# A change to a kernel

A Trainium2 kernel in raw Bass. Each change is traced through the code before it is run; then its result is given, and at the end why.

## The inputs

From the reference program:

~~~python
kernel_name = 'mk_perceiver_d4_seqx_r8_1d740d'
~~~

The reference program's inputs, by name, type and shape:

~~~text
x: float32 [8, 64, 256]
ctx_1024: float32 [8, 1601, 128]
mask_BxS2_bf1: bool [8, 1601]
L0_xattn_Wq: float32 [256, 2048]
L0_xattn_Wk: float32 [128, 2048]
L0_xattn_Wv: float32 [128, 2048]
L0_xattn_Wo: float32 [2048, 256]
L0_xattn_gq: float32 [128]
L0_xattn_gk: float32 [128]
L0_attn_w_aq: float32 [4, 4, 256, 128]
L0_attn_w_ak: float32 [4, 256, 128]
L0_attn_w_av: float32 [4, 256, 128]
L0_attn_w_ao: float32 [4, 4, 128, 256]
L0_ffn_gate_w: float32 [256, 32]
L0_ffn_wg: float32 [32, 256, 96]
L0_ffn_wu: float32 [32, 256, 96]
L0_ffn_wd: float32 [32, 96, 256]
L0_ffn_sg: float32 [256, 192]
L0_ffn_su: float32 [256, 192]
L0_ffn_sd: float32 [192, 256]
L1_xattn_Wq: float32 [256, 2048]
L1_xattn_Wk: float32 [128, 1024]
L1_xattn_Wv: float32 [128, 1024]
L1_xattn_Wo: float32 [2048, 256]
L1_attn_w_qkv: float32 [768, 256]
L1_attn_w_proj: float32 [256, 256]
L1_ffn_gate_w: float32 [1024, 256]
L1_ffn_gate_b: float32 [1024]
L1_ffn_val_w: float32 [1024, 256]
L1_ffn_val_b: float32 [1024]
L1_ffn_out_w: float32 [256, 1024]
L1_ffn_out_b: float32 [256]
L2_xattn_Wq: float32 [256, 256]
L2_xattn_bq: float32 [256]
L2_xattn_Wk: float32 [128, 256]
L2_xattn_bk: float32 [256]
L2_xattn_Wv: float32 [128, 256]
L2_xattn_bv: float32 [256]
L2_xattn_Wkv_dca: float32 [128, 512]
L2_xattn_bkv_dca: float32 [512]
L2_xattn_qn_w: float32 [16]
L2_xattn_qn_b: float32 [16]
L2_xattn_kn_w: float32 [16]
L2_xattn_kn_b: float32 [16]
L2_xattn_kn_dca_w: float32 [16]
L2_xattn_kn_dca_b: float32 [16]
L2_xattn_Wo: float32 [256, 256]
L2_xattn_bo: float32 [256]
L2_attn_attn_norm_w: float32 [256]
L2_attn_Wq: float32 [256, 256]
L2_attn_Wk: float32 [256, 256]
L2_attn_Wv: float32 [256, 256]
L2_attn_Wg: float32 [256, 256]
L2_attn_Wo: float32 [256, 256]
L2_attn_conv_wq: float32 [256, 4]
L2_attn_conv_wk: float32 [256, 4]
L2_attn_conv_wv: float32 [256, 4]
L2_attn_gnorm_w: float32 [32]
L2_attn_mlp_norm_w: float32 [256]
L2_attn_W_gate: float32 [256, 704]
L2_attn_W_down: float32 [352, 256]
L2_ffn_A: float32 [8, 64, 256]
L2_ffn_B: float32 [8, 256, 64]
L2_ffn_Wr: float32 [8, 256]
L2_ffn_br: float32 [8]
L3_xattn_Wq: float32 [256, 2048]
L3_xattn_Wk: float32 [128, 1024]
L3_xattn_Wv: float32 [128, 1024]
L3_xattn_Wo: float32 [2048, 256]
L3_attn_Q_w: float32 [16, 256, 128]
L3_attn_Q_b: float32 [16, 128]
L3_attn_K_w: float32 [16, 256, 128]
L3_attn_K_b: float32 [16, 128]
L3_attn_V_w: float32 [16, 256, 128]
L3_attn_V_b: float32 [16, 128]
L3_attn_O_w: float32 [16, 128, 256]
L3_attn_O_b: float32 [256]
L3_ffn_gate_w: float32 [256, 8]
L3_ffn_gate_b: float32 [8]
L3_ffn_expert_w: float32 [8, 256, 256]
L3_ffn_expert_b: float32 [8, 256]
~~~

## The kernel

This version passes the check below. Parts that the changes do not touch are left out, as marked.

~~~python
from contextlib import ExitStack, contextmanager
import numpy as np
import concourse.bass as bass
from concourse import mybir
SUBLAYERS = range(0, 12)
ALU = mybir.AluOpType
ACT = mybir.ActivationFunctionType
AX = mybir.AxisListType
F32 = mybir.dt.float32
BF16 = mybir.dt.bfloat16
U8 = mybir.dt.uint8
P = 128
BATCH, SEQ, DIM = 8, 64, 256
TOK = BATCH * SEQ
TILES = TOK // P
KD = DIM // P
HEADS, HD = 16, 128
CTX, CDIM = 1601, 128
QT = HEADS * SEQ // P
# ... lines 20 to 22 left out
def unique(name):
    SERIAL[0] += 1
    return f"{name}_{SERIAL[0]}"
# ... lines 26 to 33 left out
def stage(nc, *names):
    with ExitStack() as ctx:
        sems = {n: ctx.enter_context(nc.semaphore(unique(n))) for n in names}
        with nc.Block() as block:
            yield block, sems
        release_cleared()
        for s in sems.values():
            nc.sync.sem_clear(s)
        release_later(ctx)
@contextmanager
def fetch(nc, *pairs):
    with ExitStack() as ctx:
        arrived = ctx.enter_context(nc.semaphore(unique("arrived")))
        for dst, src in pairs:
            nc.sync.dma_start(dst, src).then_inc(arrived, 16)
        def fetched(engine):
            engine.wait_ge(arrived, 16 * len(pairs))
        yield fetched
        nc.sync.sem_clear(arrived)
        release_later(ctx)
# ... lines 54 to 57 left out
        self.engine, self.semaphore, self.count = engine, semaphore, 0
# ... lines 59 to 67 left out
def layernorm(nc, M, residual_in=None):
    with ExitStack() as ctx:
        stats = ctx.enter_context(nc.sbuf_tensor(unique("ln_stats"), [P, TILES, 6], F32))
        mv = ctx.enter_context(nc.sbuf_tensor(unique("ln_mv"), [P, TILES, 2], F32))
        rstd = ctx.enter_context(nc.sbuf_tensor(unique("ln_rstd"), [P, TILES], F32))
        var = ctx.enter_context(nc.sbuf_tensor(unique("ln_var"), [P, 2, TILES], F32))
        with stage(nc, "ln_step", "ln_var", "ln_root", "ln_ready", "ln_turned") as (block, S):
            @block.vector
            def _(dve):
# ... lines 77 to 85 left out
                step(nc.vector.reciprocal(rstd[:, :], rstd[:, :]))
                refine(nc, step, rstd[:, :], var[:, 0, :], var[:, 1, :])
                for t in range(TILES):
                    nc.vector.tensor_scalar(M.XN[:, t, :], M.X[:, t, :], mv[:, t, 0:1], rstd[:, t:t + 1],
                                            ALU.subtract, ALU.mult).then_inc(S["ln_ready"], 1)
            @block.tensor
            def _(pe):
                for t in range(TILES):
                    pe.wait_ge(S["ln_ready"], t + 1)
                    for k in range(KD):
                        last = nc.tensor.transpose(M.bank[k][:, t * P:(t + 1) * P],
                                                   M.XN[:, t, k * P:(k + 1) * P], M.ident[:, :])
                last.then_inc(S["ln_turned"], 1)
            @block.scalar
            def _(act):
                act.wait_ge(S["ln_var"], 1)
                nc.scalar.sqrt(rstd[:, :], var[:, 0, :]).then_inc(S["ln_root"], 1)
# ... lines 103 to 193 stand in the diff
    N = HG * SEQ
    main = CTX - 16 if dca else CTX
    tiles = [(lo, min(main, lo + P)) for lo in range(0, main, P)]
    NT = len(tiles)
    SPAN = U * NT
    NG = U * BATCH
    NI = NG * NT
    SUB, EXP, VAL = NT + 3, NT + 4, NT + 5
    RING, BANKS, KEYS = 20, 3, 3 if norm else 2
    V_BANKS, M_BANKS = ((3, 7), (5, 6)) if kind == "mask" else ((3,), (5,))
    T_BANK, X_BANK = 4, 6
    HALF = 2 * BANK
    LEAD = {"mask": 0, "rms": SPAN + 4, "dca": SPAN}[kind]
    BY_ACT = (2, 5, 8, 11) if norm else range(NT)
    PAIRS = [range(a, min(a + 2, NT)) for a in range(0, NT, 2)]
    with ExitStack() as ctx:
        def sb(name, shape, dt=F32):
            return ctx.enter_context(nc.sbuf_tensor(unique(name), shape, dt))
# ... lines 212 to 214 left out
        if not dca:
            rows = sb("ctx_rows", [P, 2, NT, CDIM])
        if kind == "mask":
            hidden8, hidden = sb("hidden8", [P, BATCH, NT], U8), sb("hidden", [P, BATCH, NT])
        if norm:
            wk, ksq = sb("wk_sb", [P, HEADS * HD]), sb("ksq", [P, 2, HALF])
            rk, var, aid = (sb(n, [P, 3, NT, HEADS]) for n in ("rk", "key_var", "key_aid"))
        if dca:
            wkv, brow, gain, pair = M.wkv, M.krow, M.key_gain, M.pair
# ... lines 224 to 227 left out
        SLOTS = 3 if norm else 1
        with stage(nc, "first_in", "keys_in0", "keys_in1", "keys_in2", "rows_in0", "rows_in1", "ready", "scored", "by_act",
# ... lines 230 to 265 left out
            def _(sp):
                if kind == "mask":
                    sp.dma_start(hidden8[:, :, :], A["mask_rows"]).then_inc(S["first_in"], 16)
                if norm:
                    sp.dma_start(wk[:, :], W["Wk"]).then_inc(S["first_in"], 16)
                for s in range(BATCH):
                    if s >= KEYS:
                        if dca:
                            sp.wait_ge(S["projected"], NT * (s - KEYS + 1))
# ... lines 275 to 282 left out
            def _(pe):
                def project_half(v, s, t, half, lo, hi, bank):
# ... lines 285 to 288 left out
                    if v >= 2:
                        pe.wait_ge(S["squared"], v - 1 if v <= LEAD else v)
# ... lines 291 to 294 left out
                    last.then_inc(S["projected"], 1)
                def project_keys(s, t):
# ... lines 297 to 304 left out
                    nc.tensor.matmul(M.bank[X_BANK + t % 2][0:hi - lo, :], ctxT[:, s % KEYS, lo:hi], wkv[:, :],
                                     start=True, stop=True).then_inc(S["projected"], 1)
# ... lines 307 to 318 left out
                for i in STEPS:
                    if i == 0 and norm:
                        pe.wait_ge(S["squared"], LEAD)
# ... lines 322 to 380 left out
                    if g is not None:
                        pe.wait_ge(S["summed"], NT * (g + 1))
# ... lines 383 to 401 left out
            def _(act):
                def square_half(v, s, t, half, lo, hi, bank):
                    act.wait_ge(S["projected"], v + 1)
# ... lines 405 to 432 left out
                for i in STEPS:
# ... lines 434 to 443 left out
                    if 0 <= i - EXP < NI:
# ... lines 445 to 447 left out
                        bias = hidden[0:m, s, t:t + 1] if kind == "mask" else 0.0
                        nc.scalar.activation(x, x, ACT.Exp, bias=bias, scale=scale).then_inc(S["exped"], 1)
                    s = key_stats(i, 3 if dca else 1)
                    if s is not None:
                        act.wait_ge(S["var_ready"], s + 1)
                        nc.scalar.sqrt(rk[:, s % SLOTS, :, :], var[:, s % SLOTS, :, :]).then_inc(S["root_ready"], 1)
                    if 0 <= i < NI and i % NT in BY_ACT:
                        g, s, t, lo, hi, m = at(i)
                        act.wait_ge(S["scored"], i + 1)
                        if i >= RING:
                            act.wait_ge(S["valued"], i - RING + 1)
                            act.wait_ge(S["summed"], i - RING + 1)
                        if norm:
                            act.wait_ge(S["scaled"], s + 1)
                            for h in range(HG):
                                q, k = slice(h * SEQ, (h + 1) * SEQ), HG * (g % U) + h
                                last = nc.scalar.activation(probs[0:m, i % RING, q], M.bank[i % BANKS][0:m, q], ACT.Identity,
                                                            scale=rk[0:m, s % SLOTS, t, k:k + 1])
                            last.then_inc(S["by_act"], 1)
                        else:
                            nc.scalar.copy(probs[0:m, i % RING, :], M.bank[i % BANKS][0:m, :]).then_inc(S["by_act"], 1)
# ... lines 469 to 477 left out
            def _(dve):
                step = Chain(dve, S["step"])
                def reduce_half(v, s, t, half, lo, hi, bank):
                    dve.wait_ge(S["squared"], v + 1)
# ... lines 482 to 484 left out
                def bias_keys(s, t):
                    m = tiles[t][1] - tiles[t][0]
                    dve.wait_ge(S["projected"], NT * s + t + 1)
# ... lines 488 to 491 left out
                def reduce_keys(s, t):
                    m, n = tiles[t][1] - tiles[t][0], NT * s + t
                    dve.wait_ge(S["squared"], n + 1)
                    nc.vector.tensor_reduce(var[0:m, 0, t, :], ksq[0:m, n % 2, :].rearrange("p (h d) -> p h d", d=16),
                                            AX.X, ALU.add).then_inc(S["reduced"], 1)
                def mean_square(s):
                    y, width, eps = var[:, s % SLOTS, :, :], (HD if norm else 16), (1e-5 if norm else 1e-6)
                    dve.wait_ge(S["reduced"], (SPAN if norm else NT) * (s + 1))
                    nc.vector.tensor_scalar(y, y, 1.0 / width, eps, ALU.mult, ALU.add).then_inc(S["var_ready"], 1)
                def inverse_root(s):
                    y, v, x = (z[:, s % SLOTS, :, :] for z in (rk, var, aid))
                    dve.wait_ge(S["root_ready"], s + 1)
# ... lines 504 to 507 left out
                    nc.vector.tensor_tensor(y, y, x, ALU.mult).then_inc(S["scaled"], 1)
# ... lines 509 to 515 left out
                for i in STEPS:
# ... lines 517 to 523 left out
                    if 0 <= i < NI:
                        g, s, t, lo, hi, m = at(i)
                        x, bank, kept = top[0:m, g % 2, :], M.bank[i % BANKS][0:m, :], probs[0:m, i % RING, :]
                        if t not in BY_ACT:
                            dve.wait_ge(S["scored"], i + 1)
                            if i >= RING:
                                dve.wait_ge(S["valued"], i - RING + 1)
                                dve.wait_ge(S["summed"], i - RING + 1)
                            dve.wait_ge(S["scaled"], s + 1)
# ... lines 533 to 569 left out
                    if g is not None:
                        z = rest[:, g % 2, :]
                        dve.wait_ge(S["sum_turned"], g + 1)
                        nc.vector.tensor_reduce(z, turned, AX.X, ALU.add).then_inc(S["sum_ready"], 1)
                        if kind == "mask":
                            dve.wait_ge(S["sum_ready"], g + 1)
                            nc.vector.tensor_scalar(z, z, 1e-30, None, ALU.max).then_inc(S["sum_clamped"], 1)
                            dve.wait_ge(S["sum_clamped"], g + 1)
                        else:
                            dve.wait_ge(S["sum_ready"], g + 1)
# ... lines 580 to 584 left out
                        else:
                            nc.vector.reciprocal(z, z).then_inc(S["rest_ready"], 1)
# ... lines 587 to 600 left out
            def _(pool):
                def scale_keys(s, n):
                    pool.wait_ge(S["scaled"], s + 1)
# ... lines 604 to 608 left out
                for i in STEPS:
                    if 0 <= i - VAL < NI:
# ... lines 611 to 614 left out
                        if t == 0:
                            if g >= 2:
                                pool.wait_ge(S["sum_turned"], g - 1)
                            nc.gpsimd.tensor_copy(a, x).then_inc(S["summed"], 1)
                        else:
                            pool.wait_ge(S["summed"], j)
                            nc.gpsimd.tensor_tensor(a, a, x, ALU.add).then_inc(S["summed"], 1)
                    if key_pair(i, NT + 4):
                        scale_keys(*key_pair(i, NT + 4))
def heads_out(nc, M, wv, wo, kv_heads, fetched):
    with ExitStack() as ctx:
        def sb(name, shape, dt=F32):
            return ctx.enter_context(nc.sbuf_tensor(unique(name), shape, dt))
        oT = sb("oT", [P, 2, TOK])
        with stage(nc, "o_ready", "o_copied", "o_used", "sum_ready") as (block, S):
            @block.tensor
            def _(pe):
                fetched(pe)
                for h in range(HEADS + 1):
                    if h < HEADS:
                        if h >= 2:
                            pe.wait_ge(S["o_copied"], h - 1)
                        v = h * kv_heads // HEADS
                        nc.tensor.matmul(M.bank[h % 2], wv[:, v * HD:(v + 1) * HD], M.QT[:, :, h, :],
# ... lines 639 to 644 left out
                        last.then_inc(S["o_used"], 1)
            @block.scalar
            def _(act):
                for h in range(HEADS):
                    act.wait_ge(S["o_ready"], h + 1)
                    if h >= 2:
                        act.wait_ge(S["o_used"], h - 1)
                    nc.scalar.copy(oT[:, h % 2, :], M.bank[h % 2]).then_inc(S["o_copied"], 1)
            @block.vector
            def _(dve):
                dve.wait_ge(S["o_used"], HEADS)
                for t in range(TILES):
                    nc.vector.tensor_tensor(M.X[:, t, :], M.X[:, t, :], M.bank[2 + t][:, 0:DIM], ALU.add)
def cross_attention(nc, M, A, layer, kind):
    W = {n[len(layer) + 1:]: a for n, a in A.items() if n.startswith(layer + "_")}
# ... lines 660 to 666 stand in the diff
            context_columns(nc, M, A, kind, HD ** -0.5, W)
            heads_out(nc, M, wv, wo, kv_heads, fetched)
def products(nc, M, loads, items, fetched=None):
    NB = 4
    rank = []
    seen = {"act": 0, "dve": 0}
    for _, _, engine, _ in items:
        seen[engine] += 1
        rank.append(seen[engine])
    with stage(nc, "loaded", "product", "act_out", "dve_out", "act_step", "dve_step") as (block, S):
        out = {"act": S["act_out"], "dve": S["dve_out"]}
        @block.sync
        def _(sp):
            for dst, src in loads:
                sp.dma_start(dst, src).then_inc(S["loaded"], 16)
        @block.tensor
        def _(pe):
            if loads:
                pe.wait_ge(S["loaded"], 16 * len(loads))
            if fetched:
                fetched(pe)
            for n, (pairs, cols, engine, _) in enumerate(items):
                if n >= NB:
                    pe.wait_ge(out[items[n - NB][2]], rank[n - NB])
                for i, (lhsT, rhs) in enumerate(pairs):
                    rows = lhsT.shape[-1] if len(lhsT.shape) == 2 else P
# ... lines 693 to 695 left out
        def take(engine, me, step):
            if loads:
                engine.wait_ge(S["loaded"], 16 * len(loads))
            if fetched:
                fetched(engine)
# ... lines 701 to 707 left out
        def _(act):
            take(act, "act", Chain(act, S["act_step"]))
        @block.vector
        def _(dve):
            take(dve, "dve", Chain(dve, S["dve_step"]))
# ... lines 713 to 716 left out
def turn(nc, M, src, dst, width, bf=None):
    chunks = (width + P - 1) // P
    psum = M.bank if bf is None else M.bank16
    ident = M.ident if bf is None else M.ident16
    with stage(nc, "turned", "copied") as (block, S):
        @block.tensor
        def _(pe):
            for c in range(chunks):
                m = min(P, width - c * P)
                if c >= 4:
                    pe.wait_ge(S["copied"], c - 3)
                for t in range(TILES):
                    last = nc.tensor.transpose(psum[c % 4][0:m, t * P:(t + 1) * P],
                                               src[:, t, c * P:c * P + m], ident[:, :])
                last.then_inc(S["turned"], 1)
        @block.scalar
        def _(act):
            for c in range(chunks):
                m = min(P, width - c * P)
                act.wait_ge(S["turned"], c + 1)
                nc.scalar.copy(dst[0:m, c, :], psum[c % 4][0:m, 0:TOK]).then_inc(S["copied"], 1)
def spread_row(nc, dst, src, n):
    return dst, src.rearrange("(o d) -> o d", o=1).broadcast_to([P, n])
def rmsnorm(nc, M, src, dst, gain, width, eps):
    G = TILES * DIM // width
    with nc.sbuf_tensor(unique("square"), [P, TILES, DIM], F32) as sq, \
            nc.sbuf_tensor(unique("mean_square"), [P, 3, G], F32) as sums, \
# ... lines 744 to 746 left out
        ms, root, scratch = (sums[:, i, :] for i in range(3))
        @block.vector
        def _(dve):
# ... lines 750 to 752 left out
            nc.vector.tensor_scalar(ms, ms, 1.0 / width, eps, ALU.mult, ALU.add).then_inc(S["ms_ready"], 1)
            dve.wait_ge(S["root_ready"], 1)
# ... lines 755 to 762 left out
        def _(act):
            act.wait_ge(S["ms_ready"], 1)
            nc.scalar.sqrt(root, ms).then_inc(S["root_ready"], 1)
def silu(nc, x, scratch):
    with stage(nc, "tanh_ready", "step") as (block, S):
        @block.scalar
        def _(act):
            nc.scalar.activation(scratch, x, ACT.Tanh, scale=0.5).then_inc(S["tanh_ready"], 1)
        @block.vector
        def _(dve):
            step = Chain(dve, S["step"])
            dve.wait_ge(S["tanh_ready"], 1)
            step(nc.vector.tensor_scalar(scratch, scratch, 0.5, 0.5, ALU.mult, ALU.add))
            nc.vector.tensor_tensor(x, x, scratch, ALU.mult)
# ... lines 777 to 789 left out
def block_queries(nc, M, A, src, heads, dh):
    per = P // dh
    with nc.sbuf_tensor(unique("block_mask"), [P, per], F32) as mask:
        with stage(nc, "loaded") as (block, S):
            @block.sync
            def _(sp):
                sp.dma_start(mask[:, :], A[f"c_block{dh}"]).then_inc(S["loaded"], 16)
            @block.vector
            def _(dve):
                dve.wait_ge(S["loaded"], 16)
                for h in range(heads):
                    nc.vector.tensor_scalar(M.QT[:, h, :], src[:, h // per, :], mask[:, h % per:h % per + 1], None, ALU.mult)
def local_attention(nc, M, A, heads, dh, keys, values, keep, bias, decay, scale):
    units = [(t, g) for t in range(TILES) for g in range(heads // 4)]
    wide = dh == HD
    with ExitStack() as ctx:
        def sb(name, shape, dt=F32):
            return ctx.enter_context(nc.sbuf_tensor(unique(name), shape, dt))
# ... lines 808 to 813 left out
        with stage(nc, "loaded", "step", "s_ready", "s_read", "max_ready", "exp_ready", "p_ready", "turned",
                   "pT_ready", "o_ready", "o_copied") as (block, S):
            loads = [(table[:, 1, :], A[bias])] if bias else []
# ... lines 817 to 821 left out
            def _(sp):
                for dst, src in loads:
                    sp.dma_start(dst, src).then_inc(S["loaded"], 16)
# ... lines 825 to 865 left out
            def _(act):
                for u in range(len(units) + 2):
                    if u < len(units) and not decay:
                        act.wait_ge(S["max_ready"], u + 1)
                        for j in range(4):
                            nc.scalar.activation(s[:, u % 2, j, :], s[:, u % 2, j, :], ACT.Exp, bias=mx[:, u % 2, j:j + 1],
                                                 scale=scale, accum_out=tot[:, u % 2, j:j + 1]).then_inc(S["exp_ready"], 1)
# ... lines 873 to 935 left out
def wide_attention(nc, M, A, layer, kv, wq_src, wk_src, wv_src, wo_src, rotary, replace, rows=None, then=None):
    GROUPS, UNITS = 4, 16
    KV = kv // GROUPS
    scale = HD ** -0.5
    with ExitStack() as ctx:
        def sb(name, shape, dt=F32):
            return ctx.enter_context(nc.sbuf_tensor(unique(name), shape, dt))
        wq, wo = sb("w_q", [P, GROUPS, KD, 4 * HD]), sb("w_o", [P, HEADS, DIM])
        wk, wv = sb("w_k", [P, GROUPS, KD, KV * HD]), sb("w_v", [P, GROUPS, KD, KV * HD])
        QT, KT, V = sb("QT", [P, 2, 4, TOK]), sb("KT", [P, 2, KV, TOK]), sb("V", [P, 2, TILES, KV * HD])
# ... lines 946 to 990 left out
        with stage(nc, "projected", "act_took", "dve_took", "rotated", "s_ready", "s_read", "max_ready", "exp_ready", "p_ready",
                   "turned", "pT_ready", "o_ready", "o_copied", "out_ready", "added", "wo_in", "step") as (block, S):
            @block.sync
            def _(sp):
                load_group(1)
                sp.dma_start(wo[:, :, :], wo_src).then_inc(S["wo_in"], 16)
                for g in range(2, GROUPS):
                    load_group(g)
                if then:
                    then()
                sp.wait_ge(S["wo_in"], 16)
# ... lines 1002 to 1004 left out
            def _(pe):
                def project(x):
# ... lines 1007 to 1099 left out
            def _(act):
                def take(x):
# ... lines 1102 to 1109 left out
                    else:
# ... lines 1111 to 1113 left out
                        if rows:
                            last = nc.scalar.activation(dst, M.bank[c % 2], ACT.Identity,
                                                        bias=qk_bias[:, "qk".index(what), h:h + 1], scale=1.0)
# ... lines 1117 to 1119 left out
                def expose(u):
                    act.wait_ge(S["max_ready"], u + 1)
                    for j in range(4):
                        last = nc.scalar.activation(s[:, u % 2, j, :], s[:, u % 2, j, :], ACT.Exp, bias=mx[:, u % 2, j:j + 1],
                                                    scale=scale, accum_out=tot[:, u % 2, j:j + 1])
# ... lines 1125 to 1225 left out
def attention_L0(nc, M, A, then=None):
# ... lines 1227 to 1234 left out
def attention_L1(nc, M, A):
    H, D = 16, 16
    with ExitStack() as ctx:
        def sb(name, shape):
            return ctx.enter_context(nc.sbuf_tensor(unique(name), shape, F32))
# ... lines 1240 to 1247 left out
        fetched = ctx.enter_context(fetch(nc, (w[:, :, :], chunked(A["L1_attn_w_qkvT"])),
# ... lines 1249 to 1277 left out
            def _(act):
                act.wait_ge(S["diff"], 1)
                nc.scalar.activation(heads, heads, ACT.Exp, scale=D ** -0.5).then_inc(S["exped"], 1)
            @block.sync
            def _(sp):
                for t in range(TILES):
                    sp.wait_ge(S["o_ready"], t + 1)
                    for half in range(2):
                        sp.dma_start(A["scratch"][2 * t + half].rearrange("h n d -> n h d"),
                                     O[half * SEQ:(half + 1) * SEQ, t, :, :]).then_inc(S["scattered"], 16)
                sp.wait_ge(S["scattered"], 16 * BATCH)
                sp.dma_start(Y[:, :, :], A["scratch"].rearrange("b h n d -> (b h n d)").rearrange(
                    "(t p c) -> p t c", p=P, c=DIM)).then_inc(S["gathered"], 16)
                sp.wait_ge(S["gathered"], 16)
# ... lines 1292 to 1295 left out
    W = {n[8:]: a for n, a in A.items() if n.startswith("L2_attn_")}
    with ExitStack() as ctx:
        def sb(name, shape):
            return ctx.enter_context(nc.sbuf_tensor(unique(name), shape, F32))
        gain = sb("gain", [P, 2, DIM])
# ... lines 1301 to 1306 left out
        loads = [(w[:, :, i, :], chunked(W[n])) for i, n in enumerate(("Wq", "Wk", "Wv", "Wg"))]
# ... lines 1308 to 1311 left out
        fetched = ctx.enter_context(fetch(nc, *loads))
# ... lines 1313 to 1319 left out
            def _(dve):
                fetched_gains(dve)
# ... lines 1322 to 1324 left out
        M.O, M.V = sb("O", [P, TILES, DIM]), sb("V", [P, TILES, DIM])
# ... lines 1326 to 1352 left out
                def _(pe):
                    for t in range(TILES):
                        for c in range(KD):
                            last = nc.tensor.transpose(M.bank[t // 2][:, (t % 2) * DIM + c * P:(t % 2) * DIM + (c + 1) * P],
                                                       vT[:, c, t * P:(t + 1) * P], M.ident[:, :])
                    last.then_inc(S["turned"], 1)
                @block.scalar
                def _(act):
                    act.wait_ge(S["turned"], 1)
                    nc.scalar.copy(M.V[:, :, :].rearrange("p t d -> p (t d)"),
                                   M.psum[:, 0:2, :].rearrange("p a b -> p (a b)"))
# ... lines 1364 to 1368 left out
            def _(dve):
                nc.vector.tensor_tensor(xr[:, :, :], xr[:, :, :], gate[:, :, :], ALU.mult)
# ... lines 1371 to 1398 left out
def last_rows(nc, M, QN, ctxl, wkv, rowp, gain, heads8, four, own, vbias):
    with ExitStack() as ctx:
        def sb(name, shape):
            return ctx.enter_context(nc.sbuf_tensor(unique(name), shape, F32))
        kd, sq, st = sb("last_keys", [P, DIM]), sb("last_squares", [P, DIM]), sb("last_stat", [P, 3, HEADS])
# ... lines 1404 to 1406 left out
        with stage(nc, "repeated", "keys_out", "vals_out", "step", "var_ready", "root_ready", "keys_ready", "keys_turned", "keysT_ready",
# ... lines 1408 to 1442 left out
            def _(act):
# ... lines 1444 to 1446 left out
                nc.scalar.activation(kT[:, :, :].rearrange("p c k -> p (c k)"), M.bank[5][:, 0:KD * P], ACT.Identity,
                                     bias=gain[:, 1:2], scale=gain[:, 0:1]).then_inc(S["keysT_ready"], 1)
# ... lines 1449 to 1500 left out
def cross_attention_L2(nc, M, A):
    D = 16
    W = {n[9:]: a for n, a in A.items() if n.startswith("L2_xattn_")}
    with ExitStack() as ctx:
        def sb(name, shape, where=ctx):
            return where.enter_context(nc.sbuf_tensor(unique(name), shape, F32))
        M.QT = sb("QT", [P, BATCH, HEADS, SEQ])
        M.OT = M.XNT
        M.wkv, M.krow = sb("wkv", [P, 2 * DIM]), sb("krow", [P, DIM])
        M.key_gain, M.pair = sb("key_gain", [P, 2]), sb("pair", [P, 32])
        wo, row = sb("wo", [P, KD, DIM]), sb("bo", [P, DIM])
        with ExitStack() as early:
            QN = sb("QN", [P, KD, TOK], early)
            q, sq = (sb(n, [P, TILES, DIM], early) for n in ("q", "sq"))
# ... lines 1515 to 1524 left out
            loads = [(w[:, :, :], chunked(W["Wq"])), spread_row(nc, qrow[:, :], W["bq"], DIM),
# ... lines 1526 to 1531 left out
            fetched = early.enter_context(fetch(nc, *loads))
# ... lines 1533 to 1559 left out
                def _(act):
                    act.wait_ge(S["var_ready"], 1)
                    nc.scalar.sqrt(st[:, 1, :], st[:, 1, :]).then_inc(S["root_ready"], 1)
            turn(nc, M, q, QN, DIM)
            with stage(nc, "copied") as (block, S):
                def spread(c, h):
                    return M.QT[:, :, 8 * c + h, :], QN[:, c, :].rearrange("p (b q) -> p b q", b=BATCH), heads8[:, h:h + 1]
                @block.vector
                def _(dve):
                    for h in range(8):
                        dst, src, keep = spread(0, h)
                        nc.vector.tensor_scalar(dst, src, keep, None, ALU.mult)
                @block.scalar
                def _(act):
                    for h in range(8):
                        dst, src, keep = spread(1, h)
                        nc.scalar.activation(dst, src, ACT.Copy, scale=keep)
# ... lines 1577 to 1587 left out
def choose(nc, M, lower, fetched, logits, chosen, E, K):
    with ExitStack() as ctx:
        def sb(name, shape):
            return ctx.enter_context(nc.sbuf_tensor(unique(name), shape, F32))
        before, same = sb("before", [P, E, E]), sb("same", [P, E, E])
# ... lines 1593 to 1606 left out
class ExpertWeights:
    E, F = 32, 96
    def __init__(self, nc, A, ctx, semaphores):
        E, F = self.E, self.F
        self.nc, self.A = nc, A
        def sb(name, shape):
            return ctx.enter_context(nc.sbuf_tensor(unique(name), shape, F32))
# ... lines 1614 to 1621 left out
    def issue(self):
        E, F, A = self.E, self.F, self.A
# ... lines 1624 to 1640 left out
def ffn_L0(nc, M, A, W):
    E, F, K = 32, 96, 6
    BLOCKS = 9
    N = TILES * BLOCKS
    with ExitStack() as ctx:
        def sb(name, shape):
            return ctx.enter_context(nc.sbuf_tensor(unique(name), shape, F32))
        score, mix, tot, chosen = sb("score", [P, TILES, E]), sb("mix", [P, TILES, E]), sb("tot", [P, TILES]), sb("chosen", [P, TILES, E])
        before, same = sb("before", [P, E, E]), sb("same", [P, E, E])
# ... lines 1650 to 1655 left out
        with stage(nc, "logits", "sigmoids", "gated", "upped", "tanhed", "shaped", "formed", "weighed", "turned", "kept", "downed",
                   "added", "step") as (block, S):
            @block.tensor
            def _(pe):
                def project(n):
                    t, b = divmod(n, BLOCKS)
                    m = width(n)
                    for w, base, done in ((W.gate, 0, S["gated"]), (W.up, 2, S["upped"])):
                        if n >= 2:
                            pe.wait_ge(S["formed"], n - 1)
                        for k in range(KD):
                            last = nc.tensor.matmul(M.bank[base + n % 2][:, 0:m], M.XNT[:, k, t * P:(t + 1) * P],
                                                    w[:, k, 4 * F * b:4 * F * b + m], start=k == 0, stop=k == KD - 1)
                        last.then_inc(done, 1)
# ... lines 1670 to 1703 left out
            def _(act):
                act.wait_ge(S["logits"], 1)
                nc.scalar.activation(score[:, :, :], M.bank[4][:, 0:TILES * E].rearrange("p (t e) -> p t e", t=TILES), ACT.Tanh,
                                     scale=0.5).then_inc(S["sigmoids"], 1)
                for n in range(N + 1):
                    if n < N:
# ... lines 1710 to 1712 left out
                        nc.scalar.activation(tanh[:, n % 2, 0:width(n)], M.bank[n % 2][:, 0:width(n)], ACT.Tanh,
                                             scale=0.5).then_inc(S["tanhed"], 1)
# ... lines 1715 to 1771 left out
def attention_and_experts_L0(nc, M, A):
    with ExitStack() as ctx, ExitStack() as semaphores:
        W = ExpertWeights(nc, A, ctx, semaphores)
# ... lines 1775 to 1778 left out
def quantise(nc, M, x, q, back, width):
    with nc.sbuf_tensor(unique("level"), [P, TILES], F32) as level, \
            nc.sbuf_tensor(unique("scaled"), [P, TILES, width], F32) as y, stage(nc, "step") as (block, S):
# ... lines 1782 to 1795 left out
def ternary(nc, M, wT, w16, level, chunks, width, fetched=None):
    n = P * chunks * width
    with nc.sbuf_tensor(unique("w_sum"), [P, 2], F32) as s, \
            nc.sbuf_tensor(unique("w_part"), [P, chunks * width // 64], F32) as part, \
            stage(nc, "step", "summed", "total") as (block, S):
        @block.vector
        def _(dve):
# ... lines 1803 to 1807 left out
            nc.vector.tensor_reduce(s[:, 0:1], part[:, :], AX.X, ALU.add).then_inc(S["summed"], 1)
# ... lines 1809 to 1816 left out
        def _(pe):
            pe.wait_ge(S["summed"], 1)
            nc.tensor.matmul(M.bank[0][:, 0:1], M.ones[:, :], s[:, 0:1], start=True, stop=True).then_inc(S["total"], 1)
def ffn_L1(nc, M, A):
    HID = 4 * DIM
    with ExitStack() as ctx:
        def sb(name, shape, dt=F32):
            return ctx.enter_context(nc.sbuf_tensor(unique(name), shape, dt))
# ... lines 1825 to 1829 left out
        fetched = ctx.enter_context(fetch(
# ... lines 1831 to 1838 left out
        turn(nc, M, q, qT, DIM, bf=True)
# ... lines 1840 to 1842 left out
            def _(dve):
                for i in range(2):
                    nc.vector.tensor_scalar(s[:, i, :], back[:, :], level[:, i:i + 1], None, ALU.mult)
        def scaled(i, t, lo):
# ... lines 1847 to 1852 left out
        with nc.sbuf_tensor(unique("tanh"), [P, TILES, HID], F32) as tanh:
# ... lines 1854 to 1856 left out
            def _(dve):
                nc.vector.tensor_tensor(gv[0][:, :, :], gv[0][:, :, :], gv[1][:, :, :], ALU.mult)
        h16, hT = sb("h16", [P, TILES, HID], BF16), sb("hT", [P, 8, TOK], BF16)
        quantise(nc, M, gv[0], h16, back, HID)
        turn(nc, M, h16, hT, HID, bf=True)
        with stage(nc, "step") as (block, S):
            @block.vector
            def _(dve):
                nc.vector.tensor_scalar(s[:, 2, :], back[:, :], level[:, 2:3], None, ALU.mult)
# ... lines 1866 to 1871 left out
def ffn_L2(nc, M, A):
    E, R = 8, 64
    with ExitStack() as ctx:
        def sb(name, shape):
            return ctx.enter_context(nc.sbuf_tensor(unique(name), shape, F32))
# ... lines 1877 to 1885 left out
        fetched = ctx.enter_context(fetch(
# ... lines 1887 to 1892 left out
            def _(dve):
                step = Chain(dve, S["step"])
                step(nc.vector.tensor_reduce(red[:, 0, :], logits[:, :, :], AX.X, ALU.max))
                nc.vector.tensor_tensor(ex[:, :, :], logits[:, :, :], red[:, 0, :].unsqueeze(2).broadcast_to([P, TILES, E]),
                                        ALU.subtract).then_inc(S["diff"], 1)
                dve.wait_ge(S["exped"], 1)
                step(nc.vector.tensor_reduce(red[:, 1, :], ex[:, :, :], AX.X, ALU.add))
                step(nc.vector.reciprocal(red[:, 1, :], red[:, 1, :]))
                step(nc.vector.tensor_scalar(red[:, 1, :], red[:, 1, :], 1.0 / R, None, ALU.mult))
                nc.vector.tensor_tensor(chosen[:, :, :], chosen[:, :, :], red[:, 1, :].unsqueeze(2).broadcast_to([P, TILES, E]), ALU.mult)
            @block.scalar
            def _(act):
                act.wait_ge(S["diff"], 1)
                nc.scalar.activation(ex[:, :, :], ex[:, :, :], ACT.Exp).then_inc(S["exped"], 1)
# ... lines 1907 to 1913 left out
def ffn_L3(nc, M, A):
    E = 8
    with ExitStack() as ctx:
        def sb(name, shape):
            return ctx.enter_context(nc.sbuf_tensor(unique(name), shape, F32))
# ... lines 1919 to 1926 left out
        loads = [spread_row(nc, brow[:, :], A["L3_ffn_expert_b"].rearrange("e d -> (e d)"), E * DIM)]
# ... lines 1928 to 1930 left out
        fetched = ctx.enter_context(fetch(nc, *loads))
# ... lines 1932 to 1936 left out
            def _(dve):
                nc.vector.tensor_scalar(chosen[:, :, :], chosen[:, :, :], 0.5, None, ALU.mult)
# ... lines 1939 to 1948 left out
def build(nc, A, out):
    with ExitStack() as ctx:
        def sb(name, shape, dt=F32):
            return ctx.enter_context(nc.sbuf_tensor(unique(name), shape, dt))
        M = Memory()
        M.nc = nc
        M.X, M.XN, M.XNT = sb("X", [P, TILES, DIM]), sb("XN", [P, TILES, DIM]), sb("XNT", [P, KD, TOK])
        M.ident, M.ident16 = sb("ident", [P, P]), sb("ident16", [P, P], BF16)
        M.ones, M.eps = sb("ones", [P, P]), sb("eps", [P, 1])
        M.psum = ctx.enter_context(nc.psum_tensor("psum", [P, 8, BANK], F32))
        M.bank = [M.psum[:, i, :] for i in range(8)]
        M.bank16 = [b.bitcast(BF16) for b in M.bank]
        x_rows = A["x"].rearrange("b s d -> (b s) d").rearrange("(t p) d -> p t d", p=P)
        out_rows = out.rearrange("b s d -> (b s) d").rearrange("(t p) d -> p t d", p=P)
        with stage(nc, "loaded") as (block, S):
            @block.sync
            def _(sp):
                sp.dma_start(M.X[:, :, :], x_rows).then_inc(S["loaded"], 16)
                sp.dma_start(M.ident[:, :], A["c_ident"]).then_inc(S["loaded"], 16)
                sp.wait_ge(S["loaded"], 32)
            @block.vector
            def _(dve):
                dve.wait_ge(S["loaded"], 32)
                nc.vector.tensor_copy(M.ident16[:, :], M.ident[:, :])
                nc.vector.memset(M.ones[:, :], 1.0)
                nc.vector.memset(M.eps[:, :], 1e-5)
        for n in SUBLAYERS:
            SUB[n](nc, M, A)
        with stage(nc, "stored") as (block, S):
            @block.sync
            def _(sp):
                sp.dma_start(out_rows, M.X[:, :, :]).then_inc(S["stored"], 16)
                sp.wait_ge(S["stored"], 16)
SUB = [
    lambda nc, M, A: cross_attention(nc, M, A, "L0_xattn", "rms"), attention_and_experts_L0, lambda nc, M, A: None,
    lambda nc, M, A: cross_attention(nc, M, A, "L1_xattn", "mask"), attention_L1, ffn_L1,
    cross_attention_L2, attention_L2, ffn_L2,
    lambda nc, M, A: cross_attention(nc, M, A, "L3_xattn", "mask"), attention_L3, ffn_L3,
]
def constants():
    row = np.arange(P)
    f32 = np.float32
    sel = (np.arange(HEADS)[:, None, None] == 2 * np.arange(QT)[None, :, None] + (row // SEQ)[None, None, :])
    same = row[:, None] // SEQ == row[None, :] // SEQ
    later = row[None, :] > row[:, None]
    C = {"c_ident": np.eye(P, dtype=f32), "c_sel": sel.astype(f32),
         "c_causal": np.where(same & ~later, 0.0, NEG).astype(f32),
# ... lines 1996 to 2001 stand in the diff
    for d in (16, 32):
        C[f"c_block{d}"] = (row[:, None] // d == np.arange(P // d)[None, :]).astype(f32)
    pos = (np.arange(TOK) % SEQ).astype(f32)
    for d in (128, 32):
        half = d // 2
        if d == 128:
            freq = np.power(f32(10000.0), -np.arange(half, dtype=f32) / f32(half)).astype(f32)
        else:
            freq = (f32(1.0) / np.power(f32(10000.0), np.arange(0, d, 2, dtype=f32) / f32(d))).astype(f32)
        angle = (freq[row % half][:, None] * pos[None, :]).astype(f32).astype(np.float64)
        C[f"c_cs{d}"] = np.stack([np.cos(angle), np.sin(angle)], 1).astype(f32)
        rot = np.zeros((P, P), f32)
        for m in range(P):
            low = m % d < half
            rot[m + half if low else m - half, m] = -1.0 if low else 1.0
        C[f"c_rot{d}"] = rot
    gamma = 1.0 - np.exp2(-5.0 - np.arange(8))
    diff = row[:, None] % SEQ - row[None, :] % SEQ
    dec = np.where((same & ~later)[:, None, :], gamma[None, :, None] ** np.maximum(diff, 0)[:, None, :], 0.0)
    C["c_decay"] = (dec * 32 ** -0.5).astype(f32)
    for e in (8, 32):
        C[f"c_lower{e}"] = np.tril(np.ones((e, e), f32), -1).reshape(-1)
    return C
def kernel(**inputs):
# ... lines 2026 to 2028 left out
    laid = {n: np.ascontiguousarray(a) for n, a in inputs.items()}
    laid["mask_BxS2_bf1"] = laid["mask_BxS2_bf1"].view(np.uint8)
    for n in ("L0_xattn", "L1_xattn", "L3_xattn"):
        w = laid[n + "_Wk"]
        laid[n + "_WkT"] = np.ascontiguousarray(w.reshape(CDIM, -1, HD).transpose(2, 1, 0))
    for n in ("L1_attn_w_qkv", "L1_attn_w_proj", "L3_attn_Q_b", "L3_attn_K_b", "L1_ffn_gate_w", "L1_ffn_val_w",
              "L1_ffn_out_w", "L2_ffn_Wr"):
        laid[n + "T"] = np.ascontiguousarray(laid[n].T)
    laid["L2_ffn_AT"] = np.ascontiguousarray(laid["L2_ffn_A"].reshape(-1, DIM).T)
    laid["L2_ffn_BT"] = np.ascontiguousarray(laid["L2_ffn_B"].transpose(0, 2, 1).reshape(-1, DIM))
    for n, v in (("key", "kn"), ("last", "kn_dca")):
        laid[f"L2_{n}_gain"] = np.ascontiguousarray(
            np.stack([np.tile(laid[f"L2_xattn_{v}_{c}"], P // 16) for c in "wb"], 1))
    for n in ("W", "b"):
        both = np.concatenate([laid[f"L2_xattn_{n}k"], laid[f"L2_xattn_{n}v"]], -1).reshape(-1, HEADS, 2, 16)
        both = both.transpose(0, 2, 1, 3).reshape(-1, 2 * DIM)
# ... lines 2045 to 2047 left out
    ctx = laid["ctx_1024"]
# ... lines 2049 to 2057 left out
    arrays, A = {}, {}
    for n, a in laid.items():
        arrays["in_" + n] = a
        A[n] = nc.dram_tensor("in_" + n, a.shape, mybir.dt.from_np(a.dtype), kind="ExternalInput").ap()
    A["scratch"] = nc.dram_tensor("scratch", (BATCH, HEADS, SEQ, 16), F32, kind="Internal").ap()
# ... lines 2063 to 2066 left out
~~~

## The check

Each version is built for the chip and then run in the instruction-level simulator with its race detector on. The run must end, and the outputs must be finite and agree with the reference within bounds. A version can fail by a data race, a semaphore race, a deadlock, NaN or inf, wrong values, a read of memory that it has not written, or a refusal by the build. The simulator fills memory that was never written with NaN and refuses most reads of bytes that still belong to an earlier tile. The race detector takes semaphore waits and drains, with what follows from them, as order. Queue order serves between TensorE's matmuls and transposes, except in the row-tile case below; on another engine it does not order a compute instruction's write after an earlier compute instruction's read, whatever the distance. It also counts as data races, when nothing orders them, two engines on one PSUM bank and 32-partition quadrant, reads included; two matmuls from different row tiles of one tiling mode into one bank and quadrant; and two Pool instructions in which different Q7 cores both read or both write the same 16 partitions, the cores being counted from each operand's start partition. A wait on an engine's compute instruction covers its earlier compute instructions. Most reads of SBUF or PSUM bytes last written under another tensor's name are refused, padding included.

## Change 1, to the kernel above

~~~diff
--- before.py
+++ after.py
@@ -103,91 +103,140 @@
                 act.wait_ge(S["ln_turned"], 1)
                 for k in range(KD):
                     nc.scalar.copy(M.XNT[:, k, :], M.bank[k][:, :])
-def head_queries(nc, M, A, Wq, WkT, kv_heads, g_q=None, g_k=None):
-    norm = g_q is not None
+def head_queries(nc, M, A, Wq, WkT, kv_heads):
     with ExitStack() as ctx:
         def sb(name, shape, dt=F32):
             return ctx.enter_context(nc.sbuf_tensor(unique(name), shape, dt))
         wq = sb("wq_sb", [P, KD, HEADS * HD])
         wkT = sb("wkT_sb", [P, kv_heads, CDIM])
-        g = sb("gain", [P, 4])
         q = sb("q_head", [P, 2, TOK])
-        sq = sb("q_square", [P, 2, TOK])
-        root = sb("q_root", [P, 2, TOK])
-        loads = [(wq[:, :, :], Wq.rearrange("(k p) f -> p k f", p=P)), (wkT[:, :, :], WkT)]
-        if norm:
-            loads += [(g[:, 0:1], g_q.rearrange("(p o) -> p o", o=1)), (g[:, 1:2], g_k.rearrange("(p o) -> p o", o=1))]
-        fetched = ctx.enter_context(fetch(nc, *loads))
+        fetched = ctx.enter_context(fetch(nc, (wq[:, :, :], Wq.rearrange("(k p) f -> p k f", p=P)), (wkT[:, :, :], WkT)))
         layernorm(nc, M)
-        with stage(nc, "step", "q_ready", "q_read", "sq_ready", "sum_ready", "root_ready", "qn_ready", "out_ready",
-                   "out_copied") as (block, S):
+        with stage(nc, "q_ready", "q_read", "out_ready", "out_copied") as (block, S):
+            @block.tensor
+            def _(pe):
+                fetched(pe)
+                for n in range(HEADS + 2):
+                    if n < HEADS:
+                        if n >= 2:
+                            pe.wait_ge(S["q_read"], n - 1)
+                        for k in range(KD):
+                            last = nc.tensor.matmul(M.bank[n % 2], wq[:, k, n * HD:(n + 1) * HD], M.XNT[:, k, :],
+                                                    start=k == 0, stop=k == KD - 1)
+                        last.then_inc(S["q_ready"], 1)
+                    if n >= 2:
+                        h = n - 2
+                        pe.wait_ge(S["q_read"], h + 1)
+                        if h >= 2:
+                            pe.wait_ge(S["out_copied"], h - 1)
+                        nc.tensor.matmul(M.bank[4 + h % 2], wkT[:, h * kv_heads // HEADS, :], q[:, h % 2, :],
+                                         start=True, stop=True).then_inc(S["out_ready"], 1)
+            @block.scalar
+            def _(act):
+                for h in range(HEADS):
+                    act.wait_ge(S["out_ready"], h + 1)
+                    nc.scalar.copy(M.QT[:, :, h, :], M.bank[4 + h % 2].rearrange(
+                        "p (b q) -> p b q", b=BATCH)).then_inc(S["out_copied"], 1)
+            @block.vector
+            def _(dve):
+                for h in range(HEADS):
+                    dve.wait_ge(S["q_ready"], h + 1)
+                    if h >= 2:
+                        dve.wait_ge(S["out_ready"], h - 1)
+                    nc.vector.tensor_copy(q[:, h % 2, :], M.bank[h % 2]).then_inc(S["q_read"], 1)
+def normalised_queries(nc, M, A, Wq, WkT, g_q, g_k):
+    BATCHES = HEADS // 4
+    with ExitStack() as ctx:
+        def sb(name, shape):
+            return ctx.enter_context(nc.sbuf_tensor(unique(name), shape, F32))
+        wq, wkT, pick = sb("wq_sb", [P, KD, HEADS * HD]), sb("wkT_sb", [P, HEADS, CDIM]), sb("row_pick", [P, 4, P])
+        g, q, sq, root = sb("gain", [P, 4]), sb("q_head", [P, 2, TOK]), sb("q_square", [P, 8, TOK]), sb("q_root", [P, 2, TOK])
+        fetched = ctx.enter_context(fetch(
+            nc, (wq[:, :, :], Wq.rearrange("(k p) f -> p k f", p=P)), (wkT[:, :, :], WkT), (pick[:, :, :], A["c_row_pick"]),
+            (g[:, 0:1], g_q.rearrange("(p o) -> p o", o=1)), (g[:, 1:2], g_k.rearrange("(p o) -> p o", o=1))))
+        layernorm(nc, M)
+        with stage(nc, "step", "projected", "q_ready", "squared", "summed", "rooted", "inverted", "folded", "kept", "spread",
+                   "scaled") as (block, S):
             @block.tensor
             def _(pe):
                 def project(h):
                     if h >= 2:
-                        pe.wait_ge(S["q_read"], h - 1)
+                        pe.wait_ge(S["q_ready"], h - 1)
+                        pe.wait_ge(S["squared"], h - 1)
                     for k in range(KD):
                         last = nc.tensor.matmul(M.bank[h % 2], wq[:, k, h * HD:(h + 1) * HD], M.XNT[:, k, :],
                                                 start=k == 0, stop=k == KD - 1)
-                    last.then_inc(S["q_ready"], 1)
-                def squares(h):
-                    pe.wait_ge(S["sq_ready"], h + 1)
-                    nc.tensor.matmul(M.bank[2 + h % 2], M.ones[:, :], sq[:, h % 2, :], start=True,
-                                     stop=True).then_inc(S["sum_ready"], 1)
+                    last.then_inc(S["projected"], 1)
                 def fold(h):
-                    pe.wait_ge(S["qn_ready"] if norm else S["q_read"], h + 1)
+                    pe.wait_ge(S["q_ready"], h + 1)
                     if h >= 2:
-                        pe.wait_ge(S["out_copied"], h - 1)
-                    nc.tensor.matmul(M.bank[4 + h % 2], wkT[:, h * kv_heads // HEADS, :], q[:, h % 2, :],
-                                     start=True, stop=True).then_inc(S["out_ready"], 1)
+                        pe.wait_ge(S["kept"], h - 1)
+                    nc.tensor.matmul(M.bank[4 + h % 2], wkT[:, h, :], q[:, h % 2, :], start=True, stop=True).then_inc(S["folded"], 1)
+                def sum_squares(b):
+                    pe.wait_ge(S["squared"], 4 * b + 4)
+                    if b >= 2:
+                        pe.wait_ge(S["rooted"], b - 1)
+                    for j in range(4):
+                        last = nc.tensor.matmul(M.bank[2 + b % 2][32 * j:32 * j + 32, :], M.ones[:, 0:32],
+                                                sq[:, (4 * b + j) % 8, :], start=True, stop=True)
+                    last.then_inc(S["summed"], 1)
+                def spread(h):
+                    pe.wait_ge(S["inverted"], h // 4 + 1)
+                    if h >= 2:
+                        pe.wait_ge(S["scaled"], h - 1)
+                    nc.tensor.matmul(M.bank[6 + h % 2], pick[:, h % 4, :], root[:, h // 4 % 2, :], start=True,
+                                     stop=True).then_inc(S["spread"], 1)
                 fetched(pe)
-                for h in range(HEADS + 2):
-                    if h < HEADS:
-                        project(h)
-                    if norm and 1 <= h <= HEADS:
-                        squares(h - 1)
-                    if h >= 2:
-                        fold(h - 2)
+                for n in range(HEADS + 7):
+                    if n < HEADS:
+                        project(n)
+                    if n % 4 == 0 and 1 <= n // 4 <= BATCHES:
+                        sum_squares(n // 4 - 1)
+                    if 1 <= n <= HEADS:
+                        fold(n - 1)
+                    if n >= 7:
+                        spread(n - 7)
             @block.scalar
             def _(act):
-                def out(h):
-                    act.wait_ge(S["out_ready"], h + 1)
-                    nc.scalar.copy(M.QT[:, :, h, :], M.bank[4 + h % 2].rearrange(
-                        "p (b q) -> p b q", b=BATCH)).then_inc(S["out_copied"], 1)
-                for h in range(HEADS + 2):
-                    if norm and h < HEADS:
-                        act.wait_ge(S["q_ready"], h + 1)
-                        nc.scalar.square(sq[:, h % 2, :], M.bank[h % 2]).then_inc(S["sq_ready"], 1)
-                    if norm and 1 <= h <= HEADS:
-                        act.wait_ge(S["sum_ready"], h)
-                        nc.scalar.activation(root[:, (h - 1) % 2, :], M.bank[2 + (h - 1) % 2], ACT.Sqrt,
-                                             bias=M.eps[:, 0:1], scale=1.0 / HD).then_inc(S["root_ready"], 1)
-                    if h >= 2:
-                        out(h - 2)
+                for n in range(HEADS + 2):
+                    if n < HEADS:
+                        act.wait_ge(S["projected"], n + 1)
+                        if n >= 8:
+                            act.wait_ge(S["summed"], n // 4 - 1)
+                        nc.scalar.square(sq[:, n % 8, :], M.bank[n % 2]).then_inc(S["squared"], 1)
+                    if n % 4 == 0 and 1 <= n // 4 <= BATCHES:
+                        b = n // 4 - 1
+                        act.wait_ge(S["summed"], b + 1)
+                        if b >= 2:
+                            act.wait_ge(S["spread"], 4 * (b - 1))
+                        nc.scalar.activation(root[:, b % 2, :], M.bank[2 + b % 2], ACT.Sqrt, bias=M.eps[:, 0:1],
+                                             scale=1.0 / HD).then_inc(S["rooted"], 1)
+                    if 1 <= n <= HEADS:
+                        act.wait_ge(S["folded"], n)
+                        nc.scalar.copy(M.QT[:, :, n - 1, :], M.bank[4 + (n - 1) % 2].rearrange(
+                            "p (b q) -> p b q", b=BATCH)).then_inc(S["kept"], 1)
             @block.vector
             def _(dve):
                 step = Chain(dve, S["step"])
                 fetched(dve)
-                if norm:
-                    step(nc.vector.tensor_tensor(g[:, 2:3], g[:, 0:1], g[:, 1:2], ALU.mult))
-                for h in range(HEADS + 1):
-                    if norm and h >= 1:
-                        n = h - 1
-                        dve.wait_ge(S["root_ready"], n + 1)
-                        dve.wait_ge(S["q_read"], n + 1)
-                        step(nc.vector.reciprocal(root[:, n % 2, :], root[:, n % 2, :]))
-                        nc.vector.tensor_tensor(q[:, n % 2, :], q[:, n % 2, :], root[:, n % 2, :],
-                                                ALU.mult).then_inc(S["qn_ready"], 1)
-                    if h < HEADS:
-                        dve.wait_ge(S["q_ready"], h + 1)
-                        if h >= 2:
-                            dve.wait_ge(S["out_ready"], h - 1)
-                        if norm:
-                            dve.wait_ge(S["sq_ready"], h + 1)
-                            nc.vector.tensor_scalar(q[:, h % 2, :], M.bank[h % 2], g[:, 2:3], None,
-                                                    ALU.mult).then_inc(S["q_read"], 1)
-                        else:
-                            nc.vector.tensor_copy(q[:, h % 2, :], M.bank[h % 2]).then_inc(S["q_read"], 1)
+                step(nc.vector.tensor_tensor(g[:, 2:3], g[:, 0:1], g[:, 1:2], ALU.mult))
+                for n in range(HEADS + 7):
+                    if n < HEADS:
+                        dve.wait_ge(S["projected"], n + 1)
+                        if n >= 2:
+                            dve.wait_ge(S["folded"], n - 1)
+                        nc.vector.tensor_scalar(q[:, n % 2, :], M.bank[n % 2], g[:, 2:3], None, ALU.mult).then_inc(S["q_ready"], 1)
+                    if n % 4 == 1 and 1 <= n // 4 <= BATCHES:
+                        b = n // 4 - 1
+                        dve.wait_ge(S["rooted"], b + 1)
+                        nc.vector.reciprocal(root[:, b % 2, :], root[:, b % 2, :]).then_inc(S["inverted"], 1)
+                    if n >= 7:
+                        h = n - 7
+                        x = M.QT[:, :, h, :]
+                        dve.wait_ge(S["spread"], h + 1)
+                        dve.wait_ge(S["kept"], h + 1)
+                        nc.vector.tensor_tensor(x, x, M.bank[6 + h % 2].rearrange("p (b q) -> p b q", b=BATCH),
+                                                ALU.mult).then_inc(S["scaled"], 1)
 def context_columns(nc, M, A, kind, scale, W):
     norm, dca = kind == "rms", kind == "dca"
     U, HG = 2, 8
@@ -660,7 +709,10 @@
     kv_heads = W["Wk"].shape[1] // HD
     with ExitStack() as ctx:
         M.QT = ctx.enter_context(nc.sbuf_tensor(unique("QT"), [P, BATCH, HEADS, SEQ], F32))
-        head_queries(nc, M, A, W["Wq"], W["WkT"], kv_heads, W.get("gq"), W.get("gk"))
+        if kind == "rms":
+            normalised_queries(nc, M, A, W["Wq"], W["WkT"], W["gq"], W["gk"])
+        else:
+            head_queries(nc, M, A, W["Wq"], W["WkT"], kv_heads)
         wv = ctx.enter_context(nc.sbuf_tensor(unique("wv_sb"), [P, kv_heads * HD], F32))
         wo = ctx.enter_context(nc.sbuf_tensor(unique("wo_sb"), [P, HEADS, DIM], F32))
         with fetch(nc, (wv[:, :], W["Wv"]), (wo[:, :, :], W["Wo"].rearrange("(h p) m -> p h m", p=P))) as fetched:
@@ -1996,6 +2048,10 @@
          "c_pair": np.where(same, 0.0, NEG).astype(f32),
          "c_keep": (same & ~later).astype(f32),
          "c_replace": np.where(same & later, -1.0e5 * HD ** 0.5, np.where(same, 0.0, NEG)).astype(f32)}
+    pick = np.zeros((P, 4, P), f32)
+    for j in range(4):
+        pick[32 * j, j, :] = 1.0
+    C["c_row_pick"] = pick
     C["c_pair_heads"] = (row[:, None] // SEQ == np.arange(32)[None, :] // 16).astype(f32)
     C["c_four_heads"] = (row[:, None] // 32 == np.arange(64)[None, :] // 16).astype(f32)
     C["c_own_rows"] = np.where(row[:, None] // SEQ == np.arange(32)[None, :] // 16, 0.0, NEG).astype(f32)
~~~

### Trace

1. Hunks in order.
 - `head_queries` loses its `norm` path: q, wq and wkT stay. Banks 0/1 take the projection and 4/5 the fold. Semaphores are q_ready, q_read, out_ready, out_copied.
 - New `normalised_queries`: sq grows to 8 slots, and root (2 slots), pick `[P,4,P]`, g and q (2 slots) are held. Banks are 0/1 projection, 2/3 sums, 4/5 fold, 6/7 spread. There are eleven semaphores.
 - `cross_attention` picks one of the two by kind.
 - `constants` adds `c_row_pick`, shape (128, 4, 128).

2. `head_queries`. PE at n=0 and 1 projects. At n=2 it waits `q_read >= 1`, projects head 2 into bank 0, then folds head 0 after `q_read >= 1`. DVE at h=2 waits `q_ready >= 3` and `out_ready >= 1`. At n=17 PE folds head 15 after `q_read >= 16` and `out_copied >= 14`. Banks 0/1 are touched by PE and DVE only, and banks 4/5 by PE and ACT only. Every reuse has a wait; this function closes.

3. Operands of the new function. Is the sum matmul legal? The stationary operand is `M.ones[:, 0:32]`, K=128 and 32 columns. The moving operand is 512 columns, one bank, and the output starts at partition 32j. The Trainium skill's TensorE page allows column tiles starting at 0/32/64/96. The four matmuls share one row tile and write different quadrants, so each `start=True` clears only its own quadrant. Legal.

4. Values. Rows 32j to 32j+31 of the sum bank all hold the sum of squares of head 4b+j. `root` is written on all 128 partitions, and `pick[32j, j, :] = 1.0` selects one row and broadcasts it. Every other row is multiplied by zero but is finite, since the sums are non-negative with eps added. Bank 6/7 receives 1/rms per column. The fold is linear in the column, so multiplying after the fold gives the same result as multiplying before. The square is taken from the raw bank, without gain, as in the removed code. The values close.

5. Deadlock, by hand.
 - PE n=4 runs `sum_squares(0)` and needs `squared >= 4`, which ACT reaches at n=3. ACT n=3 also waits `folded >= 3`, given by PE n=3.
 - ACT n=4 waits `summed >= 1`, then roots. DVE n=5 waits `projected >= 6`, `folded >= 4` and `rooted >= 1`, all available. PE n=7 runs `spread(0)` with `inverted >= 1` from DVE n=5.
 - ACT n=12, b=2, waits `summed >= 3` (PE n=12) and `spread >= 4` (PE n=10).
 - PE n=15 runs spread(8), needing `inverted >= 3` from DVE n=13 and `scaled >= 7` from DVE n=13.
 - ACT n=16 needs `summed >= 4` and `spread >= 8`, the latter from PE n=14. DVE n=17 needs `rooted >= 4`, then h=10. PE n=22 runs spread(15), needing `inverted >= 4` and `scaled >= 14` from DVE n=20.
 No cycle is found.

6. Slot reuse in SBUF. `sq[:, 0]` is rewritten at n=8 after `summed >= 1`, and slots 4 to 7 at n=12 to 15 after `summed >= 2`. `root[:, 0]` is rewritten at b=2 after `spread >= 4`, which covers the reads of heads 0 to 3, and those follow the reciprocal through inverted. `q[:, n % 2]` is rewritten after `folded >= n - 1`. The in-place QT multiply waits `kept >= h + 1`. `g[:, 2:3]` goes through `step(...)` before its use as a scalar; the body of Chain is only partly printed, and the line is kept from before. These close.

7. PSUM banks 2 to 7. Banks 2/3: PE writes b=2 after `rooted >= 1`, and ACT reads after `summed`. Banks 4/5: PE writes after `kept >= h - 1`, and ACT reads after `folded`. Banks 6/7: PE writes after `scaled >= h - 1`, and DVE reads after `spread`. One reader engine each, and all ordered.

8. PSUM banks 0 and 1. Here there are two readers. ACT: `act.wait_ge(S["projected"], n + 1)` then `nc.scalar.square(sq[:, n % 8, :], M.bank[n % 2])`. DVE: `dve.wait_ge(S["projected"], n + 1)` then `nc.vector.tensor_scalar(q[:, n % 2, :], M.bank[n % 2], g[:, 2:3], ...)`. Does anything order them?
 - n=0: ACT waits only `projected >= 1`. DVE waits fetched, its own g product, and `projected >= 1`. Neither waits for squared or q_ready of head 0. Both read bank 0, all 128 partitions.
 - n=5: DVE also waits `folded >= 4`. That follows fold(3), which needs `q_ready >= 4` and `kept >= 2`; it says nothing of square 5. `projected >= 6` follows project(5), which needed `squared >= 4` and `q_ready >= 4`, both earlier heads. On the ACT side, square 5 follows its own kept of head 3 and `projected >= 6`; neither follows q_ready 6.
 - n=15: the same shape, with `projected >= 16` on both sides and only heads up to 13 ordered by `squared >= 14`, `q_ready >= 14`.
 The removed code had `dve.wait_ge(S["sq_ready"], h + 1)` ahead of that tensor_scalar, which ordered the pair. The renamed semaphore `squared` is waited on only by PE in this function, so nothing replaces that wait.

9. Does a read against a read count? The check states that two engines on one PSUM bank and quadrant are a data race, reads included. The Trainium skill's PSUM page says likewise that ScalarE-read with VectorE-read in one bank and quadrant raises `PSUM_COLLISION`. The pair in step 8 fits exactly.

10. Could something fail earlier? SBUF growth is about 14 KiB (sq from 4 to 16 KiB, pick 2 KiB), beside wq 16, wkT 8 and QT 32 KiB; the total at this point is small against 208 KiB. `A["c_row_pick"]` depends on unprinted lines of `kernel` that lay the constants out; nothing printed points to a gap. No build refusal shows.

11. Forecast. Protocol, values and slot reuse close in steps 2 to 7. The single fault is the unordered ACT and DVE reads of banks 0 and 1, present from head 0 for all sixteen heads and independent of values. The first rms layer, L0, should meet it on its first head, reported as a PSUM bank conflict.

Verdict before the run: it fails with a data race (chance of passing: 3 in 100).

### Result

The version failed with a data race.

~~~text
PsumBankConflict: PSUM bank conflict (core 0): Activation READ(psum) and the earlier DVE READ(psum) both use PSUM bank 0, partitions 0-31, and nothing orders them: the earlier instruction is DVE instruction #23 and engine Activation is only synchronized with DVE instructions through #21.
Prior Instruction I-417 : DVE TensorScalarPtr wait:S[projected_28]>=1 out=[dt.float32@q_head_14_set:[[1024, 128], [1, 512]]] in=[dt.float32@psum_set:[[4096, 128], [1, 512]], dt.float32@gain_13_set+2:[[4, 128], [1, 1]]] op0=AluOpType.mult reverse0=False op1=AluOpType.bypass reverse1=False apply_transpose=False is_tensor_scalar_addr=False is_scalar_tensor_tensor=False is_tensor_tensor_scan=False negate_second_output=False  update:S[q_ready_29]++1
Current Instruction I-330 : ACT Activation wait:S[projected_28]>=1 out=[dt.float32@q_square_15_set:[[4096, 128], [1, 512]]] in=[dt.float32@psum_set:[[4096, 128], [1, 512]], 0, 1, 0] func=ActivationFunctionType.Square  update:S[squared_30]++1
~~~

## Trying a fix

Step 8 found this fault. The earlier read is DVE instruction #23, the TensorScalarPtr of bank 0 into `q_head_14`; the current one is the ACT Square into `q_square_15`. Both wait only for `projected_28 >= 1`, and ACT is synchronized with DVE only through #21.

~~~diff
--- before.py
+++ after.py
@@ -226,4 +226,5 @@
                         if n >= 2:
                             dve.wait_ge(S["folded"], n - 1)
+                        dve.wait_ge(S["squared"], n + 1)
                         nc.vector.tensor_scalar(q[:, n % 2, :], M.bank[n % 2], g[:, 2:3], None, ALU.mult).then_inc(S["q_ready"], 1)
                     if n % 4 == 1 and 1 <= n // 4 <= BATCHES:
~~~

Each DVE read of bank 0 or 1 now follows ACT's square of the same head, and the next projection already waits for both. The new risk is a cycle: square n needs ACT's copy of fold n-2, hence `q_ready >= n - 1`, an earlier head. At n=12, `summed >= 2` comes from PE n=8; the root's `spread >= 4` needs `scaled >= 2` from DVE n=8. No cycle follows. A hidden fault in unprinted constant handling remains a small risk. Chance of passing: 93 in 100.

The patched version passed the check.

The run confirms the added `dve.wait_ge(S["squared"], n + 1)` and the rest of the new schedule in the simulator; the patched version was not run on a chip. It cures the fault: DVE's read of a head now comes after ACT's square of that head, and so also after what ACT runs before that square. "Both wait only for `projected_28 >= 1`" is too narrow: DVE also passes `fetched(dve)` and its gain step first. The kept waits on `projected` in DVE and `squared` in `project` are now implied.

## Why change 1 failed

The rule that decides the case is the check's: two engines on one PSUM bank and 32-partition quadrant race, reads included. Before the change, `dve.wait_ge(S["sq_ready"], h + 1)` kept DVE's read behind the square; the new function has no such wait.

A chip could be hit too, where the two reads overlap in time: the Trainium skill's PSUM page reports that a ScalarE read beside a VectorE read of one bank and quadrant raises `PSUM_COLLISION` and mostly returns wrong data.

The trace in hindsight. Step 8 decided it, and it holds: it compared what each reader waits for, head by head, instead of stopping at the matmul that releases both. Step 9 supplied the rule that reads count.

Step 6 leaned on the partly printed Chain for `g[:, 2:3]`, and step 10 on unprinted lines for `c_row_pick`. The patched version keeps both and the rest of the new schedule, and its pass settles those doubts in the simulator. The runs showed no second fault.

To carry over. When a rewrite changes the waits around a PSUM bank that two engines use, check that their accesses to one 32-partition quadrant of it are still ordered, reads included: two readers released by the same matmul increment, with nothing that orders one after the other, can collide.
